# A change to a kernel

A Trainium2 kernel in raw Bass. Each change is traced through the code before it is run; then its result is given, and at the end why.

## The inputs

From the reference program:

~~~python
kernel_name = 'mk_gnn_ffn_d1_gnn_r32_e16d57'
~~~

The reference program's inputs, by name, type and shape:

~~~text
x: float32 [3125, 256]
src: int32 [53125]
dst: int32 [53125]
edge_attr_4: float32 [53125, 4]
L0_gnn_mlp_w: float32 [5, 512, 256]
L0_gnn_mlp_b: float32 [5, 256]
L0_gnn_ew1: float32 [5, 1, 128]
L0_gnn_ew2: float32 [5, 3, 128]
L0_gnn_bn_g: float32 [5, 256]
L0_gnn_bn_b: float32 [5, 256]
L0_ffn_Wg: float32 [256, 8]
L0_ffn_bg: float32 [8]
L0_ffn_bias: float32 [8]
L0_ffn_W1: float32 [8, 256, 512]
L0_ffn_b1: float32 [8, 512]
L0_ffn_W2: float32 [8, 512, 256]
L0_ffn_b2: float32 [8, 256]
~~~

## The kernel

This version passes the check below. Parts that the changes do not touch are left out, as marked.

~~~python
import concourse.bass as bass
from concourse import mybir
from contextlib import ExitStack
F32 = mybir.dt.float32
I32 = mybir.dt.int32
U32 = mybir.dt.uint32
I16 = mybir.dt.int16
U8 = mybir.dt.uint8
BF16 = mybir.dt.bfloat16
F16 = mybir.dt.float16
F8 = mybir.dt.float8e4
SIZE = {F32: 4, I32: 4, U32: 4, I16: 2, U8: 1, BF16: 2, F16: 2, F8: 1}
# ... lines 13 to 15 left out
N = 3125
D = 256
E = 53125
L = 5
P = 125
NT = N // P
H = D // 128
CH = 128
NCH = 416
NB = 4
CB = NCH // NB
# ... lines 27 to 43 left out
COLS = [(q, min(CQ, N - q)) for q in range(0, N, CQ)]
# ... lines 45 to 47 left out
LN_EPS = 1e-5
BN_EPS = 1e-5
H0_EXP = 11
LB = 13
NLB = NCH // LB
# ... lines 53 to 59 left out
J = (2 * N + NE * (TT - 1)) // TT
XB = 4
assert J % XB == 0
def gnn_ffn_program(nc, x, src, dst, edge_attr, mlp_w, mlp_b, ew1, ew2, bn_g, bn_b,
                    wg, bg, gbias, w1, b1, w2, b2, out):
    ctx = ExitStack()
    with ctx:
# ... lines 67 to 78 left out
        def sem(name):
            return ctx.enter_context(nc.semaphore(name))
        bank = [ctx.enter_context(nc.psum_tensor(f"bank{i}", [128, 512], F32)) for i in range(8)]
        keep = Region(0)
        at = keep("at", [P, NT, N], F8)
        hT_at = keep.at
        hT = keep("hT", [128, H, N], F32)
        dinvB_at = keep.at
        dinvB = keep("dinvB", [128, N], F32)
        s4T = keep("s4T", [K4, N], BF16)
        keep.at = (dinvB_at + 2 * 4 * N + 31) // 32 * 32
        maskK = keep("maskK", [K4, PARTS], F32)
        ident = keep("ident", [128, 128], F32)
# ... lines 92 to 96 left out
        iotaD0 = keep("iotaD0", [128, P + 1], I16)
        iotaD = keep("iotaD", [128, P + 1], I16)
# ... lines 99 to 104 left out
        aggT = r("aggT", [128, H, N], F32)
# ... lines 106 to 123 left out
        dst3 = r("dst3", [128, NCHP], I16)
        s16 = r("s16", [128, NCH], I16)
        iota25 = r("iota25", [128, NT], I16)
        iotaP = r("iotaP", [128, 1], F32)
        iotaD3 = r("iotaD3", [128, P, U], I16)
        ohD_at = r.at
        ohD = r("ohD", [128, 3, P, U], BF16)
        nowW = r("nowW", [128, 3, U, 12], BF16)
        gsel = r("gsel", [128, U, P + 1], BF16)
        dinvT = r("dinvT", [NT, P], F32)
        s4s = r("s4s", [P, NT, 4], F32)
        s4P = r("s4P", [P, NT, 4], F32)
        end_at = r.at
        r = Region(ohD_at)
        s4K = r("s4K", [P, NT, K4], F32)
        s4h = r("s4h", [P, 2, NT, 4], BF16)
        r = Region(end_at)
        dpart = r("dpart", [P, 3, NT], BF16)
        r = Region(xstart)
# ... lines 143 to 149 stand in the diff
        lkt = r("lkt", [128, LB * NT], F32)
        dsrc = r("dsrc", [128, NCH], F32)
        assert r.at <= w_at
        r = Region(slrow_at)
        v4 = r("v4", [128, NCH, 4], F32)
        r = Region(ohT_at)
        v4b = r("v4b", [128, NCH, 4], F32)
        r = Region(w_at)
        w12 = r("w12", [128, NCHP, 12], BF16)
        assert r.at <= w_end
        r = Region(pass1)
        keyE = r("keyE", [128, NCHP], F32)
        powE = r("powE", [128, NCHP], I32)
        sl16 = r("sl16", [128, NCHP], I16)
        iotaK = r("iotaK", [128, 2, GW], I16)
        iotaS = r("iotaS", [128, 128, U], I16)
# ... lines 166 to 177 left out
        xin = r("xin", [P, NT, D], F32)
        xrs = r("xrs", [P, NT], F32)
        xsh = r("xsh", [P, NT], F32)
# ... lines 181 to 185 left out
        assert r.at <= dinvB_at + 2 * 4 * N
        r = Region(0)
        dstI = r("dstI", [CB, NB, CH], I32)
        srcI = r("srcI", [CB, NB, CH], I32)
        eaC = r("eaC", [CB, NB, CH * 4], F32)
        dstC = r("dstC", [CB, NB, CH], F32)
        srcC = r("srcC", [CB, NB, CH], F32)
        slC = r("slC", [CB, NB, CH], I16)
        ta = r("ta", [128, NB * CH], F32)
        tb = r("tb", [128, NB * CH], F32)
        tg = r("tg", [128, NCH], F32)
        cmm = r("cmm", [CB, 2, NB], F32)
        cmmB = r("cmmB", [CB, 2 * NB, NT], F32)
# ... lines 199 to 206 left out
        xst = r("xst", [P, NT, 6], F32)
        xmv = r("xmv", [P, NT, 2], F32)
        xve = r("xve", [P, NT], F32)
        xsd = r("xsd", [P, NT], F32)
        xt1 = r("xt1", [P, NT], F32)
        r = Region(0)
        x2 = r("x2", [P, NT, D], F32)
        xn = r("xn", [P, NT, D], F32)
# ... lines 215 to 218 left out
        after = r.at
        r = Region(ohR_at)
        lgT = r("lgT", [NE, N], F32)
# ... lines 222 to 258 left out
        assert r.at <= dinvB_at + 2 * 4 * N
# ... lines 260 to 268 left out
        after = r.at
# ... lines 270 to 280 left out
        iota8 = r("iota8", [P, NE], F32)
        iotaJ = r("iotaJ", [P, J], F32)
        iotaT = r("iotaT", [P, TT], F32)
        iotaN = r("iotaN", [P, NT], F32)
        iotaX = r("iotaX", [128, 1], F32)
        assert r.at <= xstart
        xn_dram = nc.dram_tensor("xn_dram", (N, D), F32, kind="Internal").ap()
        r = Region(0)
        gix = r("gix", [128, U], I32)
        grow = r("grow", [128, U, 2, D], F16)
        dinv_dram = nc.dram_tensor("dinv_dram", (N,), F32, kind="Internal").ap()
        m_dram = nc.dram_tensor("m_dram", (N, 2 * D), F16, kind="Internal").ap()
        sl_dram = nc.dram_tensor("sl_dram", (NCH * CH,), I16, kind="Internal").ap()
        s_mem = sem("s_mem")
        s_src = sem("s_src")
        s_dst = sem("s_dst")
# ... lines 297 to 302 stand in the diff
        s_lohi = sem("s_lohi")
        s_rngp = sem("s_rngp")
        s_rng = sem("s_rng")
        s_slC = sem("s_slC")
        s_sld = sem("s_sld")
        s_dv = sem("s_dv")
        s_po = sem("s_po")
        s_var = sem("s_var")
        s_std = sem("s_std")
        s_xn = sem("s_xn")
        s_xT = sem("s_xT")
        s_xTe = sem("s_xTe")
        s_oh = [sem(f"s_oh{r}") for r in range(3)]
        s_free = [sem(f"s_free{r}") for r in range(2)]
        s_cnt = sem("s_cnt")
        s_enc = sem("s_enc")
        s_iotaK = sem("s_iotaK")
        s_nib = sem("s_nib")
        s_xf = sem("s_xf")
# ... lines 322 to 328 left out
        s_slr = [sem(f"s_slr{i}") for i in range(2)]
        s_ohT = sem("s_ohT")
# ... lines 331 to 371 left out
        s_x2 = sem("s_x2")
# ... lines 373 to 391 left out
        s_xnd = sem("s_xnd")
        s_res = sem("s_res")
        s_R = sem("s_R")
        s_place = sem("s_place")
        s_tabP = sem("s_tabP")
        s_idw = sem("s_idw")
        s_tab = sem("s_tab")
        s_xt = [sem(f"s_xt{i}") for i in range(XB)]
        s_xtT = sem("s_xtT")
        s_xtc = sem("s_xtc")
        s_h1 = sem("s_h1")
        s_h1c = sem("s_h1c")
        s_hT = sem("s_hT")
        s_hTc = sem("s_hTc")
        s_y = sem("s_y")
        s_yt = sem("s_yt")
        s_yb = sem("s_yb")
        s_nowG = sem("s_nowG")
# ... lines 410 to 415 stand in the diff
            sp.dma_start(tile[:, 0:NB - 1, :], dram[0:full * width].rearrange("(b p e) -> p b e", b=NB - 1, p=CB)).then_inc(s, 16)
            sp.wait_ge(s_mem, 1)
            sp.dma_start(tile[0:CB - 1, NB - 1, :], dram[full * width:(full + last) * width].rearrange("(p e) -> p e", p=CB - 1)).then_inc(s, 16)
            rest = E - full - last
            sp.dma_start(tile[CB - 1:CB, NB - 1, 0:rest * width], dram[(full + last) * width:E * width].rearrange("(p e) -> p e", p=1)).then_inc(s, 16)
        S4_BANKS = (1, 2)
        def s4_out(dve, t):
            dve.wait_ge(s_s4, t + 1)
            dve.tensor_reduce(s4s[:, t, :], bank[S4_BANKS[t % 2]][0:P, 0:12].rearrange("p (k j) -> p j k", j=4), axis=XYZ, op=ALU.add).then_inc(s_s4e, 1)
            dve.wait_ge(s_s4e, 2 * t + 1)
            dve.tensor_scalar(s4P[:, t, :], s4s[:, t, :], dinvP[:, t:t + 1], None, ALU.mult).then_inc(s_s4e, 1)
        def dense_before(t):
            return 6 * NT + DENSE_S * max(t, 0)
        def chunk_of(first, i, extra=0):
            return nc.s_assert_within(first + U * i + U * extra, 0, NCH - 1, skip_runtime_bounds_check_because="a tile's turns start before its last chunk")
        def first_chunk(eng, t):
# ... lines 432 to 462 left out
        def gather_dve(dve, phase, l):
# ... lines 464 to 468 left out
            with dve.Fori(0, NT) as t:
                first, last_turn, before, total = tile_turns(dve, t)
                dve.wait_ge(s_gi, (NT + 1) * use + t + 1)
                dve.tensor_scalar(iotaD[:, :], iotaD[:, :], float(P), None, ALU.add).then_inc(s_gi, 1)
                dve.wait_ge(s_gi, (NT + 1) * use + t + 2)
                dve.sem_inc(s_apart, 1)
                with dve.Fori(0, last_turn + 1) as i:
                    n = dve.snap(use * total + before + i)
                    c = chunk_of(first, i)
                    for j in range(U):
                        dve.wait_ge(s_gf, U * n + j + 1)
                        dve.tensor_scalar(gsel[:, j, :], iotaD[:, :], dstE[:, bass.ds(c + j, 1)], None, ALU.is_equal).then_inc(s_gs, 1)
# ... lines 481 to 515 left out
        def load_layer(sp, l):
            row = lambda a: a[bass.ds(l, 1), :]
            sp.dma_start(wraw[:, :, :], mlp_w[bass.ds(l, 1), :, :].rearrange("a (k p) c -> p (a k) c", p=128)).then_inc(s_w, 16)
            with nc.allow_non_contiguous_dma(reason="a few values for each channel"):
                for n, a in enumerate((mlp_b, bn_g, bn_b)):
                    sp.dma_start(prm[:, n, :], row(a).rearrange("a (h p) -> p (a h)", p=128)).then_inc(s_w, 16)
# ... lines 522 to 529 left out
        def m_rows_act(act, base, normalise=None):
            if normalise:
                normalise(0)
            for t in range(NT):
# ... lines 534 to 536 left out
                act.activation(m[:, t, 0, :], bank[t % 4][0:P, 0:D], ACT.Copy, scale=dinvP[:, t:t + 1]).then_inc(s_hi, 1)
        def row_pe(pe, base, prev, t):
# ... lines 539 to 542 left out
            for h in range(H):
                last = pe.transpose(bank[t % 4][0:P, h * 128:(h + 1) * 128], hT[:, h, t * P:(t + 1) * P], ident[:, :])
# ... lines 545 to 567 left out
            def step(ins):
                n[0] += 1
                ins.then_inc(s_ew, 1)
                dve.wait_ge(s_ew, base(EW_STEPS) + n[0])
# ... lines 572 to 622 left out
        def weights_dve(dve, loads):
# ... lines 624 to 626 left out
            last = dve.tensor_copy(ewK[:, :, :].rearrange("p h (k j) -> p h k j", j=4), ewT[:, :, :].unsqueeze(2).to_broadcast([128, H, K4 // 4, 4]))
# ... lines 628 to 641 left out
        def statistics_dve(dve, base, last_layer):
            count = [0]
            def step(ins):
                count[0] += 1
                ins.then_inc(s_ls, 1)
                dve.wait_ge(s_ls, base(LAYER_STEPS) + count[0])
            gain, offset = prm[:, 1, :], prm[:, 2, :]
            ve, sd, rt, tmp = (cf[:, n, :] for n in (0, 1, 2, 3))
            if not last_layer:
# ... lines 651 to 655 left out
                step(dve.tensor_scalar(cfi[:, 1, :], cfi[:, 0, :], -1.0, float((254 + 14) << 23), ALU.mult, ALU.add))
                step(dve.tensor_scalar(inv[:, :].bitcast(I32), cfi[:, 0, :], float(-(14 << 23)), None, ALU.add))
                step(dve.tensor_tensor(gain, gain, cfi[:, 1, :].bitcast(F32), ALU.mult))
                step(dve.tensor_tensor(offset, offset, cfi[:, 1, :].bitcast(F32), ALU.mult))
            for q, (a, w) in enumerate(COLS):
                dve.wait_ge(s_z, base(NQ) + q + 1)
                for h in range(H):
                    last = dve.bn_stats(zst[:, h, q, :], hT[:, h, a:a + w])
            step(last)
            dve.sem_inc(s_apart, 1)
            for h in range(H):
                last = dve.bn_aggr(zmv[:, h, :], zst[:, h, :, :].rearrange("p q s -> p (q s)"))
# ... lines 668 to 686 left out
                a, w = COLS[q]
                for h in range(H):
                    last = act.activation(hT[:, h, a:a + w], hT[:, h, a:a + w], ACT.Identity if last_layer else ACT.Relu,
                                          bias=cf[:, 5, h:h + 1], scale=cf[:, 4, h:h + 1])
                last.then_inc(s_h, 1)
            return normalise
        def linear_act(act, base):
            for q, (a, w) in enumerate(COLS):
                act.wait_ge(s_mlp, base(NQ) + q + 1)
                for h in range(H):
                    last = act.activation(hT[:, h, a:a + w], bank[2 * (q % 2) + h][:, 0:w], ACT.Relu, bias=prm[:, 0, h:h + 1])
                last.then_inc(s_z, 1)
            act.wait_ge(s_bv, base(1) + 1)
            act.activation(cf[:, 1, :], cf[:, 0, :], ACT.Sqrt).then_inc(s_bs, 1)
        LAYER_STEPS = 19
        FW = 16 * (3 + 1 + NE)
# ... lines 703 to 709 stand in the diff
                    sp.dma_start(b1T[:, e, :], b1[e:e + 1, :].rearrange("a (k p) -> p (a k)", p=128)).then_inc(s_fw, 16)
            sp.wait_ge(s_h, L * NQ)
            sp.dma_start(w1s[:, :, :, :].rearrange("p e k f -> p (e k) f"), w1.rearrange("e (k p) f -> p (e k) f", p=128)).then_inc(s_w1, 16)
# ... lines 713 to 730 stand in the diff
                pool.wait_ge(s_nowG, j + 1)
                pool.sem_inc(s_apart, 1)
                pool.indirect_dma_start(xtb[:, k, :], None, xn_dram[:, :], bass.IndirectOffsetOnAxis(ap=nowG[:, k:k + 1], axis=0)).then_inc(s_xt[k], 16)
            def accumulate(j, k):
                pool.tensor_copy(nowS[:, k:k + 1], rowS[:, bass.ds(j, 1)]).then_inc(s_nowS, 1)
                pool.wait_ge(s_nowS, j + 1)
                pool.wait_ge(s_yb, j + 1)
                pool.sem_inc(s_apart, 1)
                pool.indirect_dma_start(out[:, :], bass.IndirectOffsetOnAxis(ap=nowS[:, k:k + 1], axis=0), ytb[:, k, :], None,
                                        compute_op=ALU.add).then_inc(s_acc, 16)
            def group(g, first, last):
                for k in range(XB):
                    j = XB * g + k
                    if not last:
                        pool.wait_ge(s_xtT, j + 1)
                        gather(j + XB, k)
                    if not (first and k == 0):
                        pool.wait_ge(s_acc, 16 * j)
# ... lines 749 to 755 stand in the diff
                group(g, False, False)
            group(J // XB - 1, False, True)
            pool.wait_ge(s_acc, 16 * J)
        def experts_act(act):
            act.wait_ge(s_fve, 1)
            act.activation(fsd[:, :], fve[:, :], ACT.Sqrt).then_inc(s_fsd, 1)
            per = CQ // P
            def logits(q):
                a, w = COLS[q]
                act.wait_ge(s_gl, q + 1)
                act.activation(lgT[:, a:a + w], bank[4 + q % 2][0:NE, 0:w], ACT.Identity, bias=gbs[:, :]).then_inc(s_glc, 1)
            for t in range(NT):
                q = t // per
                if q >= 2 and t % per == 0:
                    act.wait_ge(s_gl, q - 1)
                act.wait_ge(s_gT, t + 1)
                act.activation(xnT[:, q % 2, :, t % per * P:(t % per + 1) * P], bank[t % 4][:, 0:H * P].rearrange("p (h n) -> p h n", h=H), ACT.Copy).then_inc(s_gTe, 1)
# ... lines 773 to 781 left out
            def rows(j, u):
                act.wait_ge(s_xtT, j + 1)
                act.activation(xtT[:, u, :, :], bank[u][:, 0:H * TT].rearrange("p (h n) -> p h n", h=H), ACT.Copy).then_inc(s_xtc, 1)
            def hidden(j, u):
                e = act.value_load(te[0:1, bass.ds(j, 1)], min_val=0, max_val=NE - 1)
                act.wait_ge(s_hT, j + 1)
                for k in range(FK):
                    last = act.activation(h1T[:, u, k, :], bank[4 + u][:, k * TT:(k + 1) * TT], ACT.Relu,
                                          bias=b1T[:, bass.ds(e, 1), k:k + 1].rearrange("p a b -> p (a b)"))
                last.then_inc(s_hTc, 1)
            act.wait_ge(s_slot, 1)
            act.wait_ge(s_fw, FW)
            rows(0, 0)
            rows(1, 1)
            hidden(0, 0)
            with act.Fori(0, (J - 2) // 2) as i:
                for u in range(2):
                    j = act.snap(2 * i + u)
                    rows(j + 2, u)
# ... lines 801 to 807 stand in the diff
                if t:
                    dve.wait_ge(s_oTe, t)
                    dve.bn_stats(fst[:, t - 1, :], x2[:, t - 1, :])
            dve.wait_ge(s_oTe, NT)
            step(dve.bn_stats(fst[:, NT - 1, :], x2[:, NT - 1, :]))
            for t in range(NT):
                last = dve.bn_aggr(fmv[:, t, :], fst[:, t, :])
            step(last)
            dve.tensor_scalar(fve[:, :], fmv[:, :, 1], LN_EPS, None, ALU.add).then_inc(s_fve, 1)
            dve.wait_ge(s_fsd, 1)
            inverse_root(frs[:, :], fve[:, :], fsd[:, :], ft1[:, :])
            dve.wait_ge(s_fw, FW)
            dve.tensor_tensor(gbs[:, :], gbr[:, 0:1], gbr[:, 1:2], ALU.add).then_inc(s_gbs, 1)
            for t in range(NT):
                dve.tensor_scalar(xn[:, t, :], x2[:, t, :], fmv[:, t, 0:1], frs[:, t:t + 1], ALU.subtract, ALU.mult).then_inc(s_fn, 1)
            dve.wait_ge(s_cst, 2)
# ... lines 824 to 834 left out
            by8 = iota8[:, :].unsqueeze(1).to_broadcast([P, NT, NE])
            for n, o in enumerate((oh1, oh2)):
                step(dve.tensor_tensor(o[:, :, :], ef[:, n, :].unsqueeze(2).to_broadcast([P, NT, NE]), by8, ALU.is_equal))
# ... lines 838 to 852 left out
            step(dve.tensor_scalar(start, start, float(TT), None, ALU.mult))
            step(dve.tensor_tensor(slm[:, :, :], incl[:, :, :], cnt[:, :, :], ALU.subtract))
            step(dve.tensor_tensor(slm[:, :, :].rearrange("p t e -> p (t e)"), slm[:, :, :].rearrange("p t e -> p (t e)"), bank[0][0:P, 0:NT * NE], ALU.add))
            step(dve.tensor_tensor(slm[:, :, :], slm[:, :, :], start.unsqueeze(1).to_broadcast([P, NT, NE]), ALU.add))
# ... lines 857 to 859 left out
            step(dve.tensor_tensor(cmpJ[:, :, :], nte[0:1, 2, :].unsqueeze(1).to_broadcast([1, J, NE]),
                                   iotaJ[0:1, :].unsqueeze(2).to_broadcast([1, J, NE]), ALU.is_le))
            step(dve.tensor_reduce(teF[:, :], cmpJ[:, :, :], axis=XYZ, op=ALU.add))
            dve.tensor_scalar(te[:, :], teF[:, :], float(NE - 1), None, ALU.min).then_inc(s_slot, 1)
            step(dve.tensor_scalar(sltile[:, :, :], slf[:, :, :], -(TT - 1) / 2, 1.0 / TT, ALU.add, ALU.mult))
            rounded(sltile[:, :, :], sltile[:, :, :], slplace[:, :, :])
            step(dve.scalar_tensor_tensor(slplace[:, :, :], sltile[:, :, :], float(-TT), slf[:, :, :], ALU.mult, ALU.add))
            for n in range(2):
                dve.tensor_tensor(idJ[:, n, :, 0, :], iotaJ[:, :].unsqueeze(1).to_broadcast([P, NT, J]),
                                  sltile[:, n, :].unsqueeze(2).to_broadcast([P, NT, J]), ALU.is_equal).then_inc(s_place, 1)
            for n in range(2):
                for k, (a, b) in enumerate(R_PIECES):
                    if n:
                        dve.wait_ge(s_idw, k + 1)
                    dve.tensor_tensor(ohR[:, a:b, :], iotaT[:, :].unsqueeze(1).to_broadcast([P, b - a, TT]),
                                      slplace[:, n, a:b].unsqueeze(2).to_broadcast([P, b - a, TT]), ALU.is_equal).then_inc(s_R, 1)
# ... lines 876 to 880 left out
            step(dve.tensor_scalar(pad[:, :], ids, 0.0, iotaX[:, :], ALU.is_equal, ALU.mult))
# ... lines 882 to 905 left out
        def experts_pe(pe):
            for t in range(NT):
# ... lines 908 to 911 left out
                for h in range(H):
                    last = pe.transpose(bank[t % 4][0:P, h * 128:(h + 1) * 128], hT[:, h, t * P:(t + 1) * P], ident[:, :])
                last.then_inc(s_oT, 1)
            def rows_up(t):
# ... lines 916 to 918 left out
                for h in range(H):
                    last = pe.transpose(bank[t % 4][:, h * P:(h + 1) * P], xn[:, t, h * 128:(h + 1) * 128], ident[0:P, 0:P])
# ... lines 921 to 924 left out
            def back(q):
                pe.wait_ge(s_glc, q + 1)
                for t in range(COLS[q][0] // P, sum(COLS[q]) // P):
                    last = pe.transpose(bank[6][0:P, t * NE:(t + 1) * NE], lgT[:, t * P:(t + 1) * P], ident[0:NE, 0:NE])
# ... lines 929 to 958 left out
            def rows(j, u, k, gathered):
                pe.wait_ge(s_xt[k], gathered)
                for h in range(H):
                    last = pe.transpose(bank[u][:, h * TT:(h + 1) * TT], xtb[:, k, h * 128:(h + 1) * 128], ident[:, :])
# ... lines 963 to 969 left out
            def across(j, u):
                pe.wait_ge(s_h1c, j + 1)
                for k in range(FK):
                    last = pe.transpose(bank[4 + u][:, k * TT:(k + 1) * TT], h1[:, u, k * 128:(k + 1) * 128], ident[:, :])
# ... lines 974 to 988 left out
                    if not (last_group and k >= XB - 2):
                        n = k + 2
                        rows(j + 2, u, n % XB, 16 * (g + n // XB + 1))
                    down(j, u, None if first and k < 2 else j - 1)
                    if not (last_group and k == XB - 1):
                        across(j + 1, 1 - u)
            rows(0, 0, 0, 16)
            rows(1, 1, 1, 16)
            up(0, 0)
            across(0, 0)
            group(0, True, False)
            with pe.Fori(1, J // XB - 1) as g:
                group(g, False, False)
            group(J // XB - 1, False, True)
        @block.sync
        def _(sp):
# ... lines 1005 to 1011 stand in the diff
            sp.wait_ge(s_slC, 1)
            sp.dma_start(sl_dram.rearrange("(b p e) -> p b e", b=NB, p=CB), slC[:, :, :]).then_inc(s_sld, 16)
            sp.wait_ge(s_sld, 16)
# ... lines 1015 to 1021 stand in the diff
            sp.dma_start(dinv_dram.rearrange("(t p) -> t p", p=P), dinvT[:, :]).then_inc(s_dBd, 16)
            sp.wait_ge(s_dBd, 16)
            sp.dma_start(dinvB[:, :], dinv_dram.rearrange("(a n) -> a n", a=1).to_broadcast([128, N])).then_inc(s_dBd, 16)
            for b in range(2, NLB):
                sp.wait_ge(s_ohT, b - 1)
                places(b)
            sp.wait_ge(s_s4, NT)
            sp.wait_ge(s_ez, 1)
            load_layer(sp, 0)
            with sp.Fori(1, L) as l:
                sp.wait_ge(s_bn, l)
                load_layer(sp, l)
            experts_sp(sp)
        @block.gpsimd
        def _(pool):
            done = [0]
            def step(ins):
                done[0] += 1
                ins.then_inc(s_po, 1)
                pool.wait_ge(s_po, done[0])
            pool.memset(dstI[:, NB - 1, :], DST_PAD)
            pool.memset(srcI[:, NB - 1, :], 0)
            pool.memset(eaC[:, NB - 1, :], 0.0).then_inc(s_mem, 1)
            step(pool.memset(ident[:, :], 0.0))
            pool.affine_select(out=ident[:, :], in_=ident[:, :], compare_op=ALU.not_equal, fill=1.0, base=0,
# ... lines 1047 to 1051 left out
            pool.iota(iotaP[:, :], pattern=[[0, 1]], base=0, channel_multiplier=1, allow_small_or_imprecise_dtypes=True)
# ... lines 1053 to 1066 left out
            pool.iota(iotaX[:, :], pattern=[[0, 1]], base=N + 1, channel_multiplier=1, allow_small_or_imprecise_dtypes=True)
# ... lines 1068 to 1074 left out
        def _(dve):
            done = [0]
            def step(ins):
                done[0] += 1
                ins.then_inc(s_dv, 1)
                dve.wait_ge(s_dv, done[0])
            def inverse_root(root, v, sd, tmp):
                step(dve.reciprocal(root, sd))
                step(dve.tensor_tensor(tmp, root, root, ALU.mult))
                step(dve.tensor_tensor(tmp, tmp, v, ALU.mult))
                step(dve.tensor_scalar(tmp, tmp, -0.5, 1.5, ALU.mult, ALU.add))
                step(dve.tensor_tensor(root, root, tmp, ALU.mult))
# ... lines 1087 to 1096 left out
            dve.tensor_copy(cmmB[:, :, :], cmm[:, :, :].rearrange("p a b -> p (a b)").unsqueeze(2).to_broadcast([CB, 2 * NB, NT])).then_inc(s_cmm, 1)
            sc = srcC[:, :, :].rearrange("p b e -> p (b e)")
            step(dve.tensor_scalar(ta[0:CB, :], sc, float(-(P // 2)), 1.0 / P, ALU.add, ALU.mult))
            rounded(tb[0:CB, :], ta[0:CB, :], ta[0:CB, :])
            dve.scalar_tensor_tensor(slC[:, :, :].rearrange("p b e -> p (b e)"), tb[0:CB, :], float(-P), sc, ALU.mult, ALU.add).then_inc(s_slC, 1)
            dve.wait_ge(s_tp, 8)
            srcE = ta[:, 0:NCH]
            step(dve.memset(srcX[:, NCH:NCHP], 0))
            step(dve.tensor_copy(srcX[:, 0:NCH], bank[1][:, 0:NCH]))
            tileE = tb[:, 0:NCH]
            step(dve.memset(dstE[:, NCH:NCHP], float(DST_PAD)))
            step(dve.memset(keyE[:, NCH:NCHP], float(DST_PAD)))
            step(dve.memset(powE[:, NCH:NCHP], 0))
            step(dve.memset(sl16[:, NCH:NCHP], 0))
            step(dve.memset(dst3[:, NCH:NCHP], DST_PAD))
            step(dve.tensor_copy(dst3[:, 0:NCH], bank[0][:, 0:NCH]))
            step(dve.tensor_copy(dstE[:, 0:NCH], bank[0][:, 0:NCH]))
            step(dve.tensor_copy(srcE, bank[1][:, 0:NCH]))
            step(dve.tensor_scalar(tg[:, :], srcE, float(-(P // 2)), 1.0 / P, ALU.add, ALU.mult))
            rounded(tileE, tg[:, :], tg[:, :])
            step(dve.scalar_tensor_tensor(sl16[:, 0:NCH], tileE, float(-P), srcE, ALU.mult, ALU.add))
            step(dve.tensor_copy(s16[:, :], tileE))
            step(dve.tensor_scalar(srcE, tileE, -(FIELDS - 1) / 2, 1.0 / FIELDS, ALU.add, ALU.mult))
            rounded(tg[:, :], srcE, srcE)
            step(dve.scalar_tensor_tensor(keyE[:, 0:NCH], tg[:, :], float(KEY), dstE[:, 0:NCH], ALU.mult, ALU.add))
# ... lines 1122 to 1131 stand in the diff
            for a in range(PARTS):
                dve.tensor_scalar(maskK[:, a:a + 1], rowK[:, 0:1], float(a), None, ALU.is_equal)
            dve.wait_ge(s_minmax, 2)
            step(dve.tensor_scalar(lohi2[:, 0:1], tlo[:, :], float(P - 1), None, ALU.add))
            step(dve.tensor_scalar(m1[:, :], bank[6][0:NT, 0:NCH], lohi2[:, 0:1], None, ALU.is_le))
            step(dve.tensor_scalar(m2[:, :], bank[7][0:NT, 0:NCH], tlo[:, :], None, ALU.is_ge))
            step(dve.tensor_tensor(m1[:, :], m1[:, :], m2[:, :], ALU.mult))
            step(dve.scalar_tensor_tensor(m2[:, :], m1[:, :], -BIG, cidx[:, :], ALU.mult, ALU.add))
            step(dve.tensor_reduce(lohi[:, 0:1], m2[:, :], axis=XYZ, op=ALU.min))
            step(dve.scalar_tensor_tensor(m2[:, :], cidx[:, :], 1.0, m1[:, :], ALU.add, ALU.mult))
            step(dve.tensor_reduce(lohi[:, 1:2], m2[:, :], axis=XYZ, op=ALU.max))
            step(dve.tensor_scalar(lohi2[:, 0:1], lohi[:, 0:1], BIG, float(MAX_FIRST), ALU.add, ALU.min))
            step(dve.tensor_tensor(lohi[:, 1:2], lohi[:, 1:2], lohi2[:, 0:1], ALU.subtract))
            step(dve.tensor_scalar(lohi[:, 1:2], lohi[:, 1:2], 1.0 / U, (U - 1) / (2 * U) - 2.0, ALU.mult, ALU.add))
            rounded(lohi2[:, 1:2], lohi[:, 1:2], lohi[:, 1:2])
            dve.tensor_scalar(lohi2[:, 1:2], lohi2[:, 1:2], float(MIN_TURNS - 2), None, ALU.max).then_inc(s_lohi, 1)
            dve.wait_ge(s_rngp, 1)
            row = rngf[:, :, :].rearrange("p a t -> p (a t)")
            step(dve.tensor_copy(row[:, 0:2 * NT], bank[0][0:1, 0:2 * NT]))
            step(dve.tensor_copy(rng[:, 0:2 * NT], row[:, 0:2 * NT]))
# ... lines 1152 to 1174 stand in the diff
                        dve.wait_ge(s_iotaK, t - 1)
                    def rows(c, r):
                        dve.tensor_tensor(ohS[r][:, :, :], iotaS[:, :, :],
                                          sl16[:, bass.ds(c, U)].unsqueeze(1).to_broadcast([128, 128, U]), ALU.is_equal)
                        for j in range(U):
                            last = dve.tensor_scalar(cnt1[r][:, j, :], iotaK[:, t % 2, :], keyE[:, bass.ds(c + j, 1)],
                                                     powE[:, bass.ds(c + j, 1)].bitcast(F32), ALU.is_equal, ALU.mult)
                        last.then_inc(s_oh[r], 1)
                    if t:
                        dve.wait_ge(s_free[0], t)
                    rows(first, 0)
                    with dve.Fori(0, middle) as i:
                        dve.wait_ge(s_free[1], before + i + 1)
                        rows(dve.snap(chunk_of(first, i, 1)), 1)
                    if t:
                        dve.wait_ge(s_cnt, t)
# ... lines 1191 to 1202 left out
            dve.tensor_scalar(flag[:, :], bank[7][0:1, 0:1], float(E), None, ALU.not_equal).then_inc(s_flag, 1)
            dve.wait_ge(s_flag, 1)
            with dve.If(dve.value_load(flag[0:1, 0:1], min_val=0, max_val=1) == 1):
                gather_dve(dve, 0, None)
                dve.tensor_copy(deg[:, :], bank[6][0:P, 0:NT]).then_inc(s_flag, 1)
                dve.wait_ge(s_flag, 2)
            step(dve.tensor_scalar(deg1[:, :], deg[:, :], 1.0, None, ALU.max))
            dve.sem_inc(s_var, 1)
            dve.wait_ge(s_std, 2)
            inverse_root(dinvP[:, :], deg1[:, :], dsd[:, :], dt1[:, :])
            step(dve.scalar_tensor_tensor(dinvP[:, :], deg[:, :], 1.0, dinvP[:, :], ALU.min, ALU.mult))
            step(dve.tensor_copy(dpart[:, 0, :], dinvP[:, :]))
            step(dve.tensor_tensor(drem[:, 0, :], dinvP[:, :], dpart[:, 0, :], ALU.subtract))
            step(dve.tensor_copy(dpart[:, 1, :], drem[:, 0, :]))
            step(dve.tensor_tensor(drem[:, 1, :], drem[:, 0, :], dpart[:, 1, :], ALU.subtract))
            step(dve.tensor_copy(dpart[:, 2, :], drem[:, 1, :]))
            dve.sem_inc(s_dpart, 1)
            m_rows_dve(dve, lambda n: 0)
            def sources(b):
# ... lines 1222 to 1228 stand in the diff
                    sources(b + 1)
                step(dve.tensor_tensor(ohs[:, b % 2, :, :], s16[:, b * LB:(b + 1) * LB].unsqueeze(2).to_broadcast([128, LB, NT]),
                                       iota25[:, :].unsqueeze(1).to_broadcast([128, LB, NT]), ALU.is_equal))
                dve.wait_ge(s_lk, b + 1)
                if b:
                    dve.wait_ge(s_ds, b)
                dve.tensor_tensor(lkt[:, :], bank[1 + b % 2][:, 0:LB * NT], ohs[:, b % 2, :, :].rearrange("p c s -> p (c s)"), ALU.mult).then_inc(s_lke, 1)
# ... lines 1236 to 1241 stand in the diff
            step(dve.tensor_tensor(v4b[:, :, :], v4[:, :, :], w12[:, 0:NCH, 0:4], ALU.subtract))
            step(dve.tensor_copy(w12[:, 0:NCH, 4:8], v4b[:, :, :]))
            step(dve.tensor_tensor(v4[:, :, :], v4b[:, :, :], w12[:, 0:NCH, 4:8], ALU.subtract))
            dve.tensor_copy(w12[:, 0:NCH, 8:12], v4[:, :, :]).then_inc(s_w12, 1)
            dve.memset(ewT[:, :, :], 0.0)
            dve.memset(inv[:, :], 2.0 ** -H0_EXP).then_inc(s_ez, 1)
            dve.wait_ge(s_w12, 1)
            dve.wait_ge(s_ez, 1)
            zero = lambda n: 0
            evicted = 0
            dve.wait_ge(s_dBd, 32)
            ahead = first_chunk(dve, 0), *turns(dve, 0)
            for t in range(NT):
                first, middle, before = ahead
                step(dve.tensor_scalar(iotaD3[:, :, :], iotaD3[:, :, :], float(P), None, ALU.add))
                def rows(c, r):
                    dve.tensor_tensor(ohD[:, r, :, :], iotaD3[:, :, :],
                                      dst3[:, bass.ds(c, U)].unsqueeze(1).to_broadcast([128, P, U]), ALU.is_equal)
# ... lines 1260 to 1279 left out
            def thrice(v):
                return v.unsqueeze(2).to_broadcast([P, NT, PARTS, 4])
# ... lines 1282 to 1286 left out
            step(dve.tensor_tensor(s4P[:, :, :], s4s[:, :, :], s4h[:, 1, :, :], ALU.subtract))
            dve.tensor_copy(part[2], thrice(s4P[:, :, :])).then_inc(s_s4K, 1)
            for g in range(evicted, H * NQ):
                evict(dve, zero, g, FIRST_BANKS)
            with dve.If(dve.value_load(flag[0:1, 0:1], min_val=0, max_val=1) == 1):
                gather_dve(dve, 1, 0)
            weights_dve(dve, LOADS)
            attributes_dve(dve, zero)
            statistics_dve(dve, zero, False)
            with dve.Fori(0, L - 2) as i:
                base = lambda n: dve.snap(i * n + n)
                aggregate_dve(dve, base, i + 1, LOADS * (i + 2))
                statistics_dve(dve, base, False)
            base = lambda n: (L - 1) * n
            aggregate_dve(dve, base, L - 1, LOADS * L)
            statistics_dve(dve, base, True)
# ... lines 1303 to 1308 stand in the diff
            def normal(t):
                act.activation(xin[:, t, :], xin[:, t, :], ACT.Identity, scale=xrs[:, t:t + 1], bias=xsh[:, t:t + 1]).then_inc(s_xn, 1)
            normal(0)
            act.wait_ge(s_sld, 16)
            for t in range(NT + 1):
                if t < NT:
                    act.wait_ge(s_cnt, t + 1)
                    if t >= 2:
                        act.wait_ge(s_nib, t - 1)
                    for b in range(GB):
                        last = act.activation(encI[:, t % 2, b * GC:(b + 1) * GC], bank[GB * (t % 2) + b][0:P, 0:GC], ACT.Copy)
                    last.then_inc(s_enc, 1)
                    if t + 1 < NT:
                        normal(t + 1)
                    act.wait_ge(s_xT, t + 1)
                    act.activation(hT[:, :, t * P:(t + 1) * P], bank[4 + t % 2][:, 0:H * P].rearrange("p (h n) -> p h n", h=H), ACT.Copy).then_inc(s_xTe, 1)
                if t:
                    u = t - 1
                    act.wait_ge(s_nib, u + 1)
                    for odd in range(2):
                        n = (FIELDS + 1 - odd) // 2
                        byte = encB[:, u % 2, odd, 0:GROUPS * P].bitcast(U8).rearrange("p (g n k) -> p k g n", g=GROUPS, k=4)
                        for f in range(n):
                            last = act.activation(at[:, odd + 2 * f:odd + 2 * f + FIELDS * (GROUPS - 1) + 1:FIELDS, u * P:(u + 1) * P],
                                                  byte[:, f, :, :], ACT.Copy, saturate=False)
                    last.then_inc(s_at, 1)
            act.wait_ge(s_var, 2)
            act.activation(dsd[:, :], deg1[:, :], ACT.Sqrt).then_inc(s_std, 1)
            act.wait_ge(s_bc, 1)
            act.activation(dinvT[:, :], bank[5][0:NT, 0:P], ACT.Copy).then_inc(s_dB, 1)
            m_rows_act(act, lambda n: 0)
            for q, (a, w) in enumerate(COLS):
                act.wait_ge(s_s4T, q + 1)
                act.activation(s4T[:, a:a + w], bank[1 + q % 2][0:K4, 0:w], ACT.Copy).then_inc(s_s4Te, 1)
            linear_act(act, lambda n: 0)
            with act.Fori(0, L - 2) as i:
                prev, base = (lambda n: act.snap(i * n)), (lambda n: act.snap(i * n + n))
                m_rows_act(act, base, normalise_act(act, prev, False))
                linear_act(act, base)
            prev, base = (lambda n: (L - 2) * n), (lambda n: (L - 1) * n)
            m_rows_act(act, base, normalise_act(act, prev, False))
            linear_act(act, base)
            last = normalise_act(act, base, True)
            for q in range(NQ):
                last(q)
            experts_act(act)
        @block.tensor
        def _(pe):
            pe.wait_ge(s_mem, 2)
            for n, tile in enumerate((dstC, srcC)):
# ... lines 1359 to 1369 stand in the diff
                    last = pe.matmul(bank[6 + n][0:NT, b * CB:(b + 1) * CB], cmmB[:, n * NB + b, :], ident[0:CB, 0:CB], start=True, stop=True)
                last.then_inc(s_minmax, 1)
            pe.wait_ge(s_lohi, 1)
# ... lines 1373 to 1378 stand in the diff
                for s in range(NT):
                    last = pe.matmul(bank[6][0:P, t:t + 1], at[:, s, t * P:(t + 1) * P], ones16[0:P, :], start=s == 0, stop=s == NT - 1)
                last.then_inc(s_deg, 1)
            for t in range(NT):
                middle, before = turns(pe, t)
                if t >= 2:
                    pe.wait_ge(s_enc, t - 1)
                def products(r, s_done):
                    for j in range(U):
                        for b in range(GB):
                            last = pe.matmul(bank[GB * (t % 2) + b][:, 0:GC], ohS[r][:, :, j], cnt1[r][:, j, b * GC:(b + 1) * GC],
                                             start=r == 0 and j == 0, stop=r == 2 and j == U - 1)
                    last.then_inc(s_done, 1)
                pe.wait_ge(s_oh[0], t + 1)
                products(0, s_free[0])
                with pe.Fori(0, middle) as i:
# ... lines 1395 to 1401 left out
                for h in range(H):
                    last = pe.transpose(bank[4 + t % 2][:, h * P:(h + 1) * P], xin[:, t, h * 128:(h + 1) * 128], ident[0:P, 0:P])
# ... lines 1404 to 1414 left out
            pe.transpose(bank[5][0:NT, 0:P], dinvP[:, :], ident[0:P, 0:P]).then_inc(s_bc, 1)
# ... lines 1416 to 1430 left out
            for b in range(NLB):
                pe.wait_ge(s_ohT, b + 1)
                if b >= 2:
                    pe.wait_ge(s_lke, b - 1)
                for c in range(LB):
                    for k in range(3):
                        last = pe.matmul(bank[1 + b % 2][:, c * NT:(c + 1) * NT], ohT[:, b % 2, c * CH:(c + 1) * CH],
# ... lines 1438 to 1461 left out
            for q, (a, w) in enumerate(COLS):
                if q >= 2:
                    pe.wait_ge(s_s4Te, q - 1)
                for t in range(a // P, (a + w) // P):
                    last = pe.transpose(bank[1 + q % 2][0:K4, t * P - a:(t + 1) * P - a], s4K[:, t, :], ident[0:P, 0:P])
# ... lines 1467 to 1483 left out
def kernel(**inputs):
# ... lines 1485 to 1493 left out
    out = nc.dram_tensor("out_rows", (N + TT, D), F32, kind="ExternalOutput").ap()
    gnn_ffn_program(nc, *args, out)
    done = run_bass_kernel_spmd(nc, [arrays], core_ids=[0])
    return done.results[0]["out_rows"][:N]
~~~

## The check

Each version is built for the chip and then run in the instruction-level simulator with its race detector on. The run must end, and the outputs must be finite and agree with the reference within bounds. A version can fail by a data race, a semaphore race, a deadlock, NaN or inf, wrong values, a read of memory that it has not written, or a refusal by the build. The simulator fills memory that was never written with NaN and refuses most reads of bytes that still belong to an earlier tile. The race detector takes semaphore waits and drains, with what follows from them, as order. Queue order serves between TensorE's matmuls and transposes, except in the row-tile case below; on another engine it does not order a compute instruction's write after an earlier compute instruction's read, whatever the distance. It also counts as data races, when nothing orders them, two engines on one PSUM bank and 32-partition quadrant, reads included; two matmuls from different row tiles of one tiling mode into one bank and quadrant; and two Pool instructions in which different Q7 cores both read or both write the same 16 partitions, the cores being counted from each operand's start partition. A wait on an engine's compute instruction covers its earlier compute instructions. Most reads of SBUF or PSUM bytes last written under another tensor's name are refused, padding included.

## Change 1, to the kernel above

~~~diff
--- before.py
+++ after.py
@@ -143,7 +143,7 @@
         eaE = r("eaE", [128, NCH, 4], F32)
         pass1 = r.at
         slrow_at = r.at
-        slrow = r("slrow", [P, 2, LB * CH], I16)
+        slrow = r("slrow", [128, 2, LB * CH], I16)
         ohT_at = r.at
         ohT = r("ohT", [P, 2, LB * CH], BF16)
         ohs = r("ohs", [128, 2, LB, NT], BF16)
@@ -297,6 +297,7 @@
         s_ea = sem("s_ea")
         s_x = sem("s_x")
         s_edges = sem("s_edges")
+        s_eaE = sem("s_eaE")
         s_cmm = sem("s_cmm")
         s_tp = sem("s_tp")
         s_minmax = sem("s_minmax")
@@ -410,6 +411,9 @@
         s_nowS = sem("s_nowS")
         s_acc = sem("s_acc")
         block = ctx.enter_context(nc.Block())
+        SPANS = ((0, 112), (112, P))
+        def node_rows(a, lo, hi):
+            return a.rearrange("(t p) d -> p t d", p=P)[lo:hi, :, :]
         def tail_dmas(sp, tile, dram, width, s):
             full = (NB - 1) * CB * CH
             last = (CB - 1) * CH
@@ -703,7 +707,8 @@
         R_PIECES = ((0, NT // 2), (NT // 2, NT))
         def experts_sp(sp):
             sp.wait_ge(s_agg, L * H * NQ)
-            sp.dma_start(x2[:, :, :], x.rearrange("(t p) d -> p t d", p=P)).then_inc(s_x2, 16)
+            for lo, hi in SPANS:
+                sp.dma_start(x2[lo:hi, :, :], node_rows(x, lo, hi)).then_inc(s_x2, 16)
             sp.dma_start(b2B[:, :, :], b2.rearrange("(a e) f -> a e f", a=1).to_broadcast([128, NE, D])).then_inc(s_fw, 16)
             with nc.allow_non_contiguous_dma(reason="a few values for each hidden channel"):
                 for e in range(NE):
@@ -713,18 +718,20 @@
             sp.wait_ge(s_oT, NT)
             sp.dma_start(w2s[:, :, :, :].rearrange("p e k d -> p (e k) d"), w2.rearrange("e (k p) d -> p (e k) d", p=128)).then_inc(s_w2, 16)
             sp.wait_ge(s_oTe, NT)
-            sp.dma_start(out[0:N, :].rearrange("(t p) d -> p t d", p=P), x2[:, :, :]).then_inc(s_res, 16)
+            for lo, hi in SPANS:
+                sp.dma_start(node_rows(out[0:N, :], lo, hi), x2[lo:hi, :, :]).then_inc(s_res, 16)
             sp.wait_ge(s_cst, 1)
             sp.dma_start(out[N:N + TT, :], zt[:, :]).then_inc(s_res, 16)
             sp.wait_ge(s_fn, NT)
-            sp.dma_start(xn_dram.rearrange("(t p) d -> p t d", p=P), xn[:, :, :]).then_inc(s_xnd, 16)
+            for lo, hi in SPANS:
+                sp.dma_start(node_rows(xn_dram, lo, hi), xn[lo:hi, :, :]).then_inc(s_xnd, 16)
         def experts_pool(pool, step):
             for n in range(2):
                 pool.wait_ge(s_place, n + 1)
                 byJ = idJ[:, n, :, 0, :]
                 step(pool.tensor_tensor(idJ[:, n, :, 1, :], byJ, wts[:, 2 - n, :].unsqueeze(2).to_broadcast([P, NT, J]), ALU.mult))
                 pool.tensor_tensor(byJ, byJ, iotaN[:, :].unsqueeze(2).to_broadcast([P, NT, J]), ALU.mult).then_inc(s_tabP, 1)
-            pool.wait_ge(s_xnd, 16)
+            pool.wait_ge(s_xnd, 32)
             pool.wait_ge(s_tab, 1)
             def gather(j, k):
                 pool.tensor_copy(nowG[:, k:k + 1], rowG[:, bass.ds(j, 1)]).then_inc(s_nowG, 1)
@@ -749,7 +756,7 @@
                     accumulate(j, k)
             for k in range(XB):
                 gather(k, k)
-            pool.wait_ge(s_res, 32)
+            pool.wait_ge(s_res, 48)
             pool.wait_ge(s_tab, 2)
             group(0, True, False)
             with pool.Fori(1, J // XB - 1) as g:
@@ -801,7 +808,7 @@
                     hidden(j + 1, 1 - u)
             hidden(J - 1, 1)
         def experts_dve(dve, step, rounded, inverse_root):
-            dve.wait_ge(s_x2, 16)
+            dve.wait_ge(s_x2, 32)
             for t in range(NT):
                 dve.wait_ge(s_oT, t + 1)
                 dve.tensor_tensor(x2[:, t, :], x2[:, t, :], bank[t % 4][0:P, 0:D], ALU.add).then_inc(s_oTe, 1)
@@ -1005,7 +1012,8 @@
             tail_dmas(sp, dstI, dst, 1, s_dst)
             tail_dmas(sp, srcI, src, 1, s_src)
             tail_dmas(sp, eaC, edge_attr.rearrange("e j -> (e j)"), 4, s_ea)
-            sp.dma_start(xin[:, :, :], x.rearrange("(t p) d -> p t d", p=P)).then_inc(s_x, 16)
+            for lo, hi in SPANS:
+                sp.dma_start(xin[lo:hi, :, :], node_rows(x, lo, hi)).then_inc(s_x, 16)
             sp.dma_start(wgs[:, :, :], wg.rearrange("(h p) e -> p h e", p=128)).then_inc(s_fw, 16)
             sp.dma_start(gbr[:, 0:1], bg.rearrange("(e a) -> e a", a=1)).then_inc(s_fw, 16)
             sp.dma_start(gbr[:, 1:2], gbias.rearrange("(e a) -> e a", a=1)).then_inc(s_fw, 16)
@@ -1015,7 +1023,7 @@
             sp.wait_ge(s_dpart, 1)
             row = sl_dram.rearrange("(b e) -> b e", b=NLB)
             def places(b):
-                sp.dma_start(slrow[:, b % 2, :], row[b:b + 1, :].to_broadcast([P, LB * CH])).then_inc(s_slr[b % 2], 16)
+                sp.dma_start(slrow[:, b % 2, :], row[b:b + 1, :].to_broadcast([128, LB * CH])).then_inc(s_slr[b % 2], 16)
             places(0)
             places(1)
             sp.wait_ge(s_dB, 1)
@@ -1122,10 +1130,6 @@
             step(dve.scalar_tensor_tensor(srcE, tg[:, :], float(-FIELDS), tileE, ALU.mult, ALU.add))
             step(dve.tensor_scalar(srcE, srcE, 4.0, 127.0, ALU.mult, ALU.add))
             step(dve.tensor_scalar(powE[:, 0:NCH], srcE, float(2 ** 23), None, ALU.mult))
-            dve.wait_ge(s_tp, 12)
-            for j in range(4):
-                dve.wait_ge(s_tp, 9 + j)
-                dve.tensor_copy(eaE[:, :, j], bank[2 + j][:, 0:NCH])
             dve.wait_ge(s_mem, 3)
             step(dve.tensor_scalar(rowK[:, 0:1], iotaP[0:K4, :], -(K4 // PARTS - 1) / 2, PARTS / K4, ALU.add, ALU.mult))
             rounded(rowK[:, 0:1], rowK[:, 0:1], rowK[:, 1:2])
@@ -1152,23 +1156,23 @@
             step(dve.tensor_tensor_scan(rngf[:, 2, :], ones[0:1, 0:NT], rngf[:, 1, :], 0.0, ALU.mult, ALU.add))
             step(dve.tensor_copy(rng[:, 3 * NT:3 * NT + 1], rngf[:, 2, NT - 1:NT]))
             dve.tensor_tensor(rng[:, 2 * NT:3 * NT], rngf[:, 2, :], rngf[:, 1, :], ALU.subtract).then_inc(s_rng, 1)
-            dve.wait_ge(s_x, 16)
-            for t in range(NT):
-                last = dve.bn_stats(xst[:, t, :], xin[:, t, :])
-            step(last)
-            for t in range(NT):
-                last = dve.bn_aggr(xmv[:, t, :], xst[:, t, :])
-            step(last)
-            dve.tensor_scalar(xve[:, :], xmv[:, :, 1], LN_EPS, None, ALU.add).then_inc(s_var, 1)
-            dve.wait_ge(s_std, 1)
-            inverse_root(xrs[:, :], xve[:, :], xsd[:, :], xt1[:, :])
-            step(dve.tensor_scalar(xrs[:, :], xrs[:, :], float(2 ** H0_EXP), None, ALU.mult))
-            dve.scalar_tensor_tensor(xsh[:, :], xmv[:, :, 0], -1.0, xrs[:, :], ALU.mult, ALU.mult).then_inc(s_xf, 1)
             dve.wait_ge(s_rng, 1)
-            dve.wait_ge(s_xf, 1)
             dve.sem_inc(s_free[1], 1)
             dve.sem_inc(s_freeD[1], 1)
             for t in range(NT + 1):
+                if t == 1:
+                    dve.wait_ge(s_x, 32)
+                    for n in range(NT):
+                        last = dve.bn_stats(xst[:, n, :], xin[:, n, :])
+                    step(last)
+                    for n in range(NT):
+                        last = dve.bn_aggr(xmv[:, n, :], xst[:, n, :])
+                    step(last)
+                    dve.tensor_scalar(xve[:, :], xmv[:, :, 1], LN_EPS, None, ALU.add).then_inc(s_var, 1)
+                    dve.wait_ge(s_std, 1)
+                    inverse_root(xrs[:, :], xve[:, :], xsd[:, :], xt1[:, :])
+                    step(dve.tensor_scalar(xrs[:, :], xrs[:, :], float(2 ** H0_EXP), None, ALU.mult))
+                    dve.scalar_tensor_tensor(xsh[:, :], xmv[:, :, 0], -1.0, xrs[:, :], ALU.mult, ALU.mult).then_inc(s_xf, 1)
                 if t < NT:
                     first, (middle, before) = first_chunk(dve, t), turns(dve, t)
                     if t >= 2:
@@ -1222,7 +1226,7 @@
                 dve.wait_ge(s_slr[b % 2], 16 * (b // 2 + 1))
                 if b >= 2:
                     dve.wait_ge(s_lk, b - 1)
-                dve.tensor_scalar(ohT[:, b % 2, :], slrow[:, b % 2, :], iotaP[0:P, :], None, ALU.is_equal).then_inc(s_ohT, 1)
+                dve.tensor_scalar(ohT[:, b % 2, :], slrow[0:P, b % 2, :], iotaP[0:P, :], None, ALU.is_equal).then_inc(s_ohT, 1)
             sources(0)
             for b in range(NLB):
                 if b + 1 < NLB:
@@ -1236,6 +1240,7 @@
                 dve.wait_ge(s_lke, b + 1)
                 dve.tensor_reduce(dsrc[:, b * LB:(b + 1) * LB], lkt[:, :].rearrange("p (c s) -> p c s", s=NT), axis=XYZ, op=ALU.add).then_inc(s_ds, 1)
             dve.wait_ge(s_ds, NLB)
+            dve.wait_ge(s_eaE, 4)
             step(dve.tensor_tensor(v4[:, :, :], eaE[:, :, :], dsrc[:, :].unsqueeze(2).to_broadcast([128, NCH, 4]), ALU.mult))
             step(dve.memset(w12[:, NCH:NCHP, :], 0.0))
             step(dve.tensor_copy(w12[:, 0:NCH, 0:4], v4[:, :, :]))
@@ -1303,6 +1308,9 @@
             experts_dve(dve, step, rounded, inverse_root)
         @block.scalar
         def _(act):
+            for j in range(4):
+                act.wait_ge(s_tp, 9 + j)
+                act.activation(eaE[:, :, j], bank[2 + j][:, 0:NCH], ACT.Copy).then_inc(s_eaE, 1)
             act.wait_ge(s_var, 1)
             act.activation(xsd[:, :], xve[:, :], ACT.Sqrt).then_inc(s_std, 1)
             act.wait_ge(s_xf, 1)
@@ -1359,11 +1367,6 @@
                 pe.wait_ge(s_edges, n + 1)
                 for b in range(NB):
                     pe.transpose(bank[n][:, b * CB:(b + 1) * CB], tile[:, b, :], ident[0:CB, 0:CB]).then_inc(s_tp, 1)
-            pe.wait_ge(s_ea, 48)
-            for j in range(4):
-                for b in range(NB):
-                    last = pe.transpose(bank[2 + j][:, b * CB:(b + 1) * CB], eaC[:, b, j:j + 4 * (CH - 1) + 1:4], ident[0:CB, 0:CB])
-                last.then_inc(s_tp, 1)
             pe.wait_ge(s_cmm, 1)
             for n in range(2):
                 for b in range(NB):
@@ -1373,6 +1376,12 @@
             for n in range(2):
                 last = pe.matmul(bank[0][0:1, n * NT:(n + 1) * NT], lohi2[:, n:n + 1], ident[0:NT, 0:NT], start=True, stop=True)
             last.then_inc(s_rngp, 1)
+            pe.wait_ge(s_ea, 48)
+            for j in range(4):
+                for b in range(NB):
+                    last = pe.transpose(bank[2 + j][:, b * CB:(b + 1) * CB], eaC[:, b, j:j + 4 * (CH - 1) + 1:4], ident[0:CB, 0:CB])
+                last.then_inc(s_tp, 1)
+            pe.wait_ge(s_eaE, 4)
             pe.wait_ge(s_rng, 1)
             def degrees(t):
                 pe.wait_ge(s_at, t + 1)
~~~

### Trace

1. Hunks in order.
   - `slrow` grows from P=125 to 128 partitions.
   - `s_eaE` is a new semaphore.
   - `SPANS` = (0,112),(112,125) and `node_rows` are added.
   - The load of `x2`, the store to `out` and the store to `xn_dram` are each split in two.
   - Waits change: `s_xnd` 16→32, `s_res` 32→48, `s_x2` 16→32.
   - The `xin` load is split.
   - `places` broadcasts to 128 partitions.
   - The DVE copies of banks 2-5 into `eaE` are removed.
   - The input LayerNorm moves to `t == 1` of the DVE tile loop, with `s_x` 16→32, and DVE's `wait_ge(s_xf, 1)` is dropped.
   - `ohT` reads `slrow[0:P]`.
   - `wait_ge(s_eaE, 4)` is added before `v4`.
   - ACT opens with four `eaE` copies.
   - The PE transposes of `eaC` move after `s_rngp`, followed by `wait_ge(s_eaE, 4)`.

2. `slrow`: bytes per partition are 2·13·128·2 = 6656 before and after, so no offset moves. Partitions 125-127 are newly written; could they overlay live `keyE`, `powE` or `sl16`, which start at the same `pass1`? The DMA follows `sp.wait_ge(s_dpart, 1)`. That increment comes after DVE's whole counting loop and the waited steps on `dinvP`. The old 125 partitions of the same columns needed the same order. For b=2, `places` waits `s_ohT` ≥ 1, which means ohT(0) has finished reading slot 0; for b=31 it waits 30, covering ohT(29), slot 1. `v4` later overlays `slrow`, after DVE has waited each `s_slr` full count. The rows above 124 are never read as `slrow`, and `v4` rewrites what it reads. This closes.

3. Split DMAs. `x2`: two DMAs add 32 and DVE waits 32, the total, so no partial count can pass. `out`: 16+16 for rows plus 16 for `zt` gives 48, and Pool waits 48. `xn_dram`: 32 against 32. `xin`: 32 against 32. The Trainium skill (DMA page) warns that two in-flight DMAs sharing a semaphore can meet a smaller wait early; every printed wait here asks for the full sum. Row coverage: 0..111 and 112..124 make 125 partitions, each with 25 tiles of 256. `node_rows` slices dim 0 of the permuted view, so it matches `x2[lo:hi]`. `FW` = 16·(3+1+NE) counts other DMAs only.

4. `eaC` to `eaE`. PE gives `s_tp` 8 increments from the dst/src transposes, then later 9..12. DVE's remaining wait is 8, reached before the moved block. ACT waits 9, 10, 11, 12, copying bank 2, 3, 4, 5. While ACT reads bank 2, PE writes bank 3, so there is no shared bank. PE then waits `s_eaE` 4 before `products`, so bank reuse (banks 2-3 by counting at t=1, bank 4 by xin transposes at t=0) comes after ACT's reads. All `s_tp` increments come from PE in issue order, and the PSUM page states that matmuls complete in program order.

5. Could PE, ACT and DVE wait in a ring? PE reaches the `eaC` block after `s_lohi`, which DVE sets without ACT in the printed lines; `s_rngp` is set before the block. ACT starts with the four copies and needs only PE. `s_ea` 48 comes from SP's three tail DMAs, which need Pool memsets. PE then needs `s_rng`, which DVE posts after `s_rngp`. No ring.

6. Does late reading of `eaC` collide with `at`? `at` is at byte 0, 25·3125 = 78125 bytes, overlaying `eaC`. ACT writes `at` only in its loop at t ≥ 1, after waiting `s_tp` 12 in its prologue; the twelfth increment covers the last `eaC` read. On the write side, PE waits `s_ea` 48 and `s_mem` 2; Pool's `eaC` memset carries the first `s_mem` increment and SP's last-slice DMAs also wait it. The new ACT writer of `eaE` comes after `s_tp` 9, hence after `s_lohi`, so earlier DVE users of those bytes are ordered too. The copy is fp32 PSUM to SBUF, legal for ACT, and 4·104 = 416 columns are all written.

7. The reader of `eaE`: `v4` now waits `s_eaE` 4, the total. Four increments come from one engine, and PE's wait is also 4. Closed.

8. LayerNorm at t=1. Does DVE t=0 need anything ACT makes only after `s_xf`? At t=0: `rows(first, 0)`, then the `middle` loop waits `s_free[1]` ≥ before+i+1 (first value 1, posted by DVE itself, later ones by PE products). The `s_cnt` wait is under `if t`. PE at t=0 runs `products`, needing `s_oh`, `s_rng` and `s_eaE`, whose ACT copies come before `s_xf`; its transposes of `xin` need ACT's `normal(0)`. Lines 1191-1202 and 1395-1401 are left out, so the exact place of those transposes is unseen. DVE at t=1 enters LayerNorm before any new wait on PE, so even if PE stalls on `xin`, DVE proceeds: `s_x` 32, `s_var` 1, ACT Sqrt, `s_std` 1, `s_xf`. ACT then does `normal(0)`, reaches `s_cnt` 1 and `s_enc`. PE resumes. At t=2 and t=25 nothing new is asked.

9. LayerNorm scratch (`xst`, `xmv`, `xve`, `xsd`, `xt1`) lies in Region(0), also under `at`. Could ACT write `at` for u=0 while DVE still reads `xmv`? ACT's prologue waits `s_xf` 1 before its loop, and that increment rides on the last instruction reading `xmv`. `xsd` is written by ACT itself and read by DVE's reciprocal before `s_xf`. Ordered.

10. Dropped DVE wait on `s_xf`: it gave DVE completion of `xsh`. `xsh` is read by ACT under its own `s_xf` wait, and DVE's printed loop does not read it. Reuse of those bytes comes after ACT's `normal` and `s_xTe` chains. The inner loop uses `n`, so `t` is not shadowed; `last` in `rows` is local. `s_var` stays 1 then 2 and `s_std` 1 then 2, each step waited in between.

11. Weighing: the riskiest access is the late LayerNorm scratch under `at`, closed by ACT's `wait_ge(s_xf, 1)`; next is `eaC` under `at`, closed by ACT's `s_tp` 12. All increased DMA counts match. Residual doubt lies in the unprinted ends of the DVE and PE tile iterations. The forecast is that the version passes.

Verdict before the run: it passes the check (chance of passing: 84 in 100).

### Result

The version passed the check. It also gave the right result on a Trainium2 chip.

## Why change 1 passed

A near version deadlocked:

~~~text
DeadlockException: Deadlock detected!
simulate(): machine quiescent with 50 timeline(s) still parked — deadlock:
  core 0 I-12472: parked on SemWait { wait: SyncWait { sync_type: semaphore, id: 127, ant_name: Some("s_cnt"), wait_mode: sem_ge_imm, wait_value: Some(2), wait_reg: None }, receive_overhead_ns: 8 }
  core 0 I-13543: parked on SemWait { wait: SyncWait { sync_type: semaphore, id: 122, ant_name: Some("s_oh0"), wait_mode: sem_ge_imm, wait_value: Some(2), wait_reg: None }, receive_overhead_ns: 29 }
[cut]
~~~

From that version to this one:

~~~diff
--- before.py
+++ after.py
@@ -1163,9 +1163,9 @@
                 if t == 1:
                     dve.wait_ge(s_x, 32)
-                    for t in range(NT):
-                        last = dve.bn_stats(xst[:, t, :], xin[:, t, :])
+                    for n in range(NT):
+                        last = dve.bn_stats(xst[:, n, :], xin[:, n, :])
                     step(last)
-                    for t in range(NT):
-                        last = dve.bn_aggr(xmv[:, t, :], xst[:, t, :])
+                    for n in range(NT):
+                        last = dve.bn_aggr(xmv[:, n, :], xst[:, n, :])
                     step(last)
                     dve.tensor_scalar(xve[:, :], xmv[:, :, 1], LN_EPS, None, ALU.add).then_inc(s_var, 1)
~~~

The easiest place to break was the LayerNorm block moved inside `for t in range(NT + 1)` at `if t == 1`. Its two inner loops must not rebind `t`, because the rest of the same iteration still uses it. The rule is Python's: a `for` leaves its variable at the last value. The version that passes writes `for n in range(NT)`.

In the near version the inner loops used `t`, so after them `t` was 24. `if t < NT` still held, so `first_chunk`, `turns` and the waits were built for tile 24: `dve.wait_ge(s_iotaK, t - 1)` asks for 23 and `dve.wait_ge(s_free[0], t)` for 24. Of the `products(0, s_free[0])` calls PE had completed only the one of tile 0, so `s_free[0]` stood at 1 and `rows(first, 0)` for the second tile never ran.

The message fits. One wait is on `s_oh0` for 2, which is PE's `pe.wait_ge(s_oh[0], t + 1)` at tile 1. The other is on `s_cnt` for 2, which is ACT's `act.wait_ge(s_cnt, t + 1)` at tile 1. DVE's own parked wait is not in the printed part, so it likely stood at `s_iotaK` or `s_free[0]`, and which of the two is not shown. Before the move the same loops used `t` harmlessly, since they stood ahead of the tile loop.

The trace in hindsight. The forecast was right. Step 10 decided it with "The inner loop uses `n`, so `t` is not shadowed", and step 8 traced the order of waits around the moved block.



Step 4's "banks 2-3 by counting at t=1" needs `GB`, which is not printed. Step 9's placing of `xst` in Region(0) and step 10's reuse of the `xsh` bytes rest on left-out lines. Step 8 named its own left-out lines. The run settles these doubts for the simulator: no deadlock and no reported overlap. The correct chip result is a separate observation and does not prove each ordering.

To carry over. When a block with its own Python loops is moved inside an unrolled loop, check that no inner loop variable reuses the outer name that later waits and indices in the same iteration read.
